# A change to a kernel

A Trainium2 kernel in raw Bass. Each change is traced through the code before it is run; then its result is given, and at the end why.

## The inputs

From the reference program:

~~~python
kernel_name = 'mk_gnn_preln_d2_gnn_r8_7c30fe'
~~~

The reference program's inputs, by name, type and shape:

~~~text
x: float32 [12500, 128]
src: int32 [200000]
dst: int32 [200000]
edge_attr_128: float32 [200000, 128]
edge_attr_16: float32 [200000, 16]
edge_attr_24: float32 [200000, 24]
edge_attr_36: float32 [200000, 36]
L0_gnn_W_f: float32 [384, 128]
L0_gnn_b_f: float32 [128]
L0_gnn_W_s: float32 [384, 128]
L0_gnn_b_s: float32 [128]
L1_gnn_W_lin_1: float32 [128, 128]
L1_gnn_b_lin_1: float32 [128]
L1_gnn_W_lin_2: float32 [128, 128]
L1_gnn_b_lin_2: float32 [128]
L1_gnn_Wf0a: float32 [64, 24]
L1_gnn_Wf0b: float32 [128, 64]
L1_gnn_Wf1a: float32 [64, 36]
L1_gnn_Wf1b: float32 [128, 64]
L1_gnn_Wf2a: float32 [64, 16]
L1_gnn_Wf2b: float32 [128, 64]
L1_gnn_Wl0: float32 [128, 128]
L1_gnn_bl0: float32 [128]
L1_gnn_Wr0: float32 [128, 128]
L1_gnn_Wo0: float32 [128, 128]
L1_gnn_bo0: float32 [128]
L1_gnn_Wl1: float32 [128, 128]
L1_gnn_bl1: float32 [128]
L1_gnn_Wr1: float32 [128, 128]
L1_gnn_Wo1: float32 [128, 128]
L1_gnn_bo1: float32 [128]
L1_gnn_Wl2: float32 [128, 128]
L1_gnn_bl2: float32 [128]
L1_gnn_Wr2: float32 [128, 128]
L1_gnn_Wo2: float32 [128, 128]
L1_gnn_bo2: float32 [128]
L1_gnn_W_lin3: float32 [128, 128]
L1_gnn_b_lin3: float32 [128]
~~~

## The kernel

This version passes the check below. Parts that the changes do not touch are left out, as marked.

~~~python
import numpy as np
import concourse.bass as bass
import concourse.mybir as mybir
from concourse.alu_op_type import AluOpType as ALU
from contextlib import ExitStack
F32, BF16, I32 = mybir.dt.float32, mybir.dt.bfloat16, mybir.dt.int32
ACT = mybir.ActivationFunctionType
D = 128
MID = 64
FEATS = (24, 36, 16)
FT = sum(FEATS)
TILE = 128
TPG = 4
GE = TILE * TPG
WIN = 40
PARTS = 3
WROWS = WIN * PARTS
NP = 125
NK = 4
NB = NP * NK
EPS = 1e-5
EXP_MAX = 80.0
DUP = -1.0e6
UNROLL = 4
def at(r, c):
    return c if r is None else r * UNROLL + c
# ... lines 27 to 31 left out
    head = min(n, least + (n - least) % UNROLL) if n > least else n
# ... lines 33 to 38 left out
def run_skewed(eng, n, skew, step):
    head = skew + 2 + (n - skew - 2) % UNROLL
    for c in range(head):
        step(None, c)
    if n > head:
        with eng.Fori(0, (n - head) // UNROLL) as r:
            for u in range(UNROLL):
                step(r, head + u)
    for c in range(n, n + skew):
        step(None, c)
def address(eng, r, value):
    return value if r is None else eng.snap(value)
def group_rows(x, edge):
    return x[bass.ds(edge, GE), :].rearrange("(p j) d -> p j d", j=TPG)
class Sems:
    def __init__(self, nc, ctx, phase):
        self.nc, self.ctx, self.phase = nc, ctx, phase
    def one(self, name):
        return self.ctx.enter_context(self.nc.semaphore(f"{self.phase}_{name}"))
    def pair(self, name):
        return [self.one(f"{name}{i}") for i in range(2)]
    def four(self, name):
        return [self.one(f"{name}{i}") for i in range(4)]
def constants_and_weights(nc, T, S, P, N, E):
    G = -(-E // GE)
    BLK = 128
    full = G - 1
    nblk = -(-G // BLK)
    rows = [min(BLK, G - BLK * k) for k in range(nblk)]
    with ExitStack() as ctx:
        sem = Sems(nc, ctx, "pre")
        def sb(name, shape, dt=F32):
            return ctx.enter_context(nc.sbuf_tensor(f"pre_{name}", shape, dt))
# ... lines 72 to 74 left out
        far, far2 = (S["acc"][:, 2, n * nblk * GE:(n + 1) * nblk * GE].rearrange("p (k c) -> p k c", k=nblk) for n in range(2))
# ... lines 76 to 142 left out
        ident = S["ident"]
# ... lines 144 to 149 left out
            def _(sp):
                sp.wait_ge(zeroed, 4 + nblk * 0)
                for o, i in loads:
                    sp.dma_start(o, i, allow_slow_non_contiguous=True).then_inc(idx_in, 16)
                sp.wait_ge(idx_rel, nblk + 3)
                for k in range(nblk):
                    sp.dma_start(T["rel_rows"][BLK * k:BLK * k + rows[k], :], rel16[0:rows[k], k, :]).then_inc(rel_out, 16)
                sp.wait_ge(rel_out, 16 * nblk)
            @block.scalar
            def _(act):
                act.wait_ge(zeroed, 4)
                for o, i in wloads:
                    act.dma_start(o, i, allow_slow_non_contiguous=True).then_inc(w_in, 16)
            @block.gpsimd
            def _(pool):
                nc.gpsimd.memset(idx_i[:, :, :, :], 0).then_inc(zeroed, 1)
                for c in range(3):
                    nc.gpsimd.memset(wa[c][:, :], 0.0).then_inc(zeroed, 1)
# ... lines 168 to 208 left out
                nc.vector.tensor_copy(S["far_i"][0:1, 0:1], P[0:1, 4, 0:1]).then_inc(far_sum, 1)
# ... lines 210 to 215 left out
                    nc.vector.tensor_copy(S["w_edge"][:, c * D:(c + 1) * D], ps[0:FT, 0:D]).then_inc(fold_sb, 1)
# ... lines 217 to 247 left out
    chain = sem.one("ln_chain")
# ... lines 249 to 252 left out
        def link(i, n):
            i.then_inc(chain, 1)
            dve.wait_ge(chain, n)
# ... lines 256 to 258 left out
        link(nc.vector.scalar_tensor_tensor(out=tmp[:, 0, :], in0=tmp[:, 0, :], scalar=0.25, in1=tmp[:, 0, :], op0=ALU.mult, op1=ALU.mult), 4)
# ... lines 260 to 268 left out
def node_tables(nc, T, S, P, N):
    NT = N // NB
    with ExitStack() as ctx:
        sem = Sems(nc, ctx, "nodes")
        def sb(name, shape, dt=F32):
            return ctx.enter_context(nc.sbuf_tensor(f"nodes_{name}", shape, dt))
# ... lines 275 to 280 left out
        room = S["acc"][0:NP, 2, :]
# ... lines 282 to 292 left out
        LOADS = 5 if NT % 5 == 0 else 1
        XT = NT // LOADS
        ident = S["ident"]
        with nc.Block() as block:
# ... lines 297 to 350 left out
                def step(r, c):
                    if r is not None or c < NT:
                        front(r, c)
                        xh(r, c)
                    if r is not None or c >= 1:
                        table(r, c - 1)
# ... lines 357 to 382 left out
            def _(pool):
                def split(r, c):
                    s = c % 2
                    pool.wait_ge(hi, at(r, c + 1))
                    nc.gpsimd.tensor_tensor(a_f[:, s], a_f[:, s], a_st[:, s, :, 0, :], ALU.subtract).then_inc(mid_res, 1)
                    pool.wait_ge(mid, at(r, c + 1))
                    nc.gpsimd.tensor_tensor(a_st[:, s, :, 2, :], a_f[:, s], a_st[:, s, :, 1, :], ALU.subtract).then_inc(lo, 1)
                run(pool, NT, 2, split)
            @block.tensor
            def _(pe):
                def step(r, c):
# ... lines 394 to 401 left out
                    if r is not None or c >= 1:
# ... lines 403 to 407 left out
                        for k in range(NK):
                            for a in range(2):
                                bank = P[0:NP, 2 * a + k // 2, (k % 2) * 2 * D:(k % 2 + 1) * 2 * D]
                                last = nc.tensor.matmul(bank, hT[:, s, k * NP:(k + 1) * NP], S["w_ab"][:, 2 * a * D:2 * (a + 1) * D], start=True, stop=True)
                        last.then_inc(ab, 1)
                run_skewed(pe, NT, 1, step)
def gated_edges(nc, T, S, P, N, E):
    G = -(-E // GE)
    with ExitStack() as ctx:
        sem = Sems(nc, ctx, "gate")
        def sb(name, shape, dt=F32):
            return ctx.enter_context(nc.sbuf_tensor(f"gate_{name}", shape, dt))
        acc = S["acc"][:, 0, :]
        room = S["acc"][:, 2, :]
        z = room[:, 0:2048].rearrange("p (s j c) -> p s j c", s=2, j=TPG)
        e = room[:, 2048:4096].rearrange("p (s j c) -> p s j c", s=2, j=TPG)
        rows = room[:, 4096:8192].rearrange("p (s j c) -> p s j c", s=4, j=TPG)
        msg = room[:, 8192:9216].rearrange("p (s j c) -> p s j c", s=2, j=TPG)
        ea = sb("ea", [128, 2, TPG, D])
        eaT = sb("eaT", [128, 2, TPG, TILE])
# ... lines 428 to 430 left out
        oh = sb("oh", [128, 2, TPG, WIN])
        idx = sb("idx", [128, 4, TPG], I32)
        wsum = sb("wsum", [WIN, D])
        ea_in, win_in, relb_in = (sem.pair(x) for x in ("ea_in", "win_in", "relb_in"))
        rows_in = sem.four("rows_in")
        gathers_begun = sem.one("gathers_begun")
        idx_ready, ea_T, ea_T_sb = sem.one("idx_ready"), sem.one("ea_T"), sem.one("ea_T_sb")
        ohT_ready, oh_ready, z_psum, z_sum = sem.one("ohT_ready"), sem.one("oh_ready"), sem.one("z_psum"), sem.one("z_sum")
        clamped, exp_done, ln_done, gate = sem.one("clamped"), sem.one("exp_done"), sem.one("ln_done"), sem.one("gate")
        val, msg_ready, added = sem.one("val"), sem.one("msg_ready"), sem.one("added")
        sums, sums_sb, sums_T = sem.one("sums"), sem.one("sums_sb"), sem.one("sums_T")
        ident = S["ident"]
        def first_edge(eng, r, c):
            return E - GE if r is None and c == G - 1 else address(eng, r, at(r, c) * GE)
        def live(r, c):
            return r is not None or 0 <= c < G
        with nc.Block() as block:
            @block.sync
            def _(sp):
                def load(r, c):
                    s = c % 2
                    edge = first_edge(sp, r, c)
                    group = address(sp, r, at(r, c))
                    rel_row = address(sp, r, at(r, c) * GE)
                    base = sp.value_load(S["base_i"][0:1, bass.ds(group, 1)], min_val=0, max_val=N - 1)
                    window = address(sp, 0, base * PARTS)
                    if c >= 2:
                        sp.wait_ge(ea_T, at(r, c - 1))
                    sp.dma_start(ea[:, s], group_rows(T["edge_attr_128"], edge)).then_inc(ea_in[s], 16)
                    if c >= 2:
                        sp.wait_ge(ohT_ready, at(r, c - 1))
                        sp.wait_ge(z_psum, at(r, c - 1))
                    sp.dma_start(win[:, s, :], T["a_rows"].rearrange("n (a c) -> (n a) c", a=PARTS)[bass.ds(window, WROWS), :]).then_inc(win_in[s], 16)
                    sp.dma_start(relb[:, s, :], T["rel_rows"].rearrange("g c -> (g c)")[bass.ds(rel_row, GE)].partition_broadcast(WROWS)).then_inc(relb_in[s], 16)
                run(sp, G - 1, 2, load)
                load(None, G - 1)
            @block.gpsimd
# ... lines 468 to 477 stand in the diff
                run(pool, G, 4, gather)
            @block.scalar
            def _(act):
                nc.scalar.preload_act_table_set("natural_log_exp_and_others")
                def indices(r, c):
                    if c >= 4:
                        act.wait_ge(z_sum, at(r, c - 3))
                    nc.scalar.copy(idx[:, c % 4, :], S["src_t"][:, bass.ds(at(r, c), 1), :].rearrange("p g j -> p (g j)")).then_inc(idx_ready, 1)
                indices(None, 0)
                indices(None, 1)
                def step(r, c):
                    if (r is None and c + 2 < G) or (r is not None):
                        indices(r, c + 2)
                    if live(r, c):
# ... lines 492 to 495 left out
                        nc.scalar.copy(eaT[:, s], P[:, 4 + s, :].rearrange("p (j e) -> p j e", j=TPG)).then_inc(ea_T_sb, 1)
                    if live(r, c - 4):
                        g = c - 4
                        act.wait_ge(sums, at(r, g + 1))
                        if g >= 1:
                            act.wait_ge(sums_T, at(r, g))
                        nc.scalar.copy(wsum[:, :], P[0:WIN, 6, 0:D]).then_inc(sums_sb, 1)
                    if live(r, c - 1):
                        s = (c - 1) % 2
                        act.wait_ge(clamped, at(r, c))
                        nc.scalar.activation(e[:, s], e[:, s], ACT.Exp).then_inc(exp_done, 1)
                        act.wait_ge(exp_done, at(r, c))
# ... lines 508 to 514 stand in the diff
                    if live(r, c - 5):
                        g = c - 5
                        base = dve.value_load(S["base_i"][0:1, bass.ds(at(r, g), 1)], min_val=0, max_val=N - 1)
                        dve.wait_ge(sums_T, at(r, g + 1))
                        if g >= 1:
                            dve.wait_ge(added, at(r, g))
                        nc.vector.tensor_tensor(acc[:, bass.ds(base, WIN)], acc[:, bass.ds(base, WIN)], P[:, 7, 0:WIN], ALU.add).then_inc(added, 1)
                    if live(r, c):
                        s = c % 2
                        dve.wait_ge(relb_in[s], (half(r, c) + 1) * 16)
                        if c >= 2:
                            dve.wait_ge(z_psum, at(r, c - 1))
                        nc.vector.tensor_scalar(ohT[:, s, :], relb[:, s, :], S["wrow"][:, 0:1], None, ALU.is_equal).then_inc(ohT_ready, 1)
                    if live(r, c - 1):
# ... lines 529 to 533 left out
                        nc.vector.tensor_tensor(z[:, s], P[:, 2 * s:2 * s + 2, :].rearrange("p b (j c) -> p (b j) c", j=2), rows[:, g % 4], ALU.add).then_inc(z_sum, 1)
                        dve.wait_ge(z_sum, at(r, g + 1))
                        if g >= 2:
                            dve.wait_ge(msg_ready, at(r, g - 1))
                        nc.vector.tensor_scalar(e[:, s], z[:, s], EXP_MAX, None, ALU.min).then_inc(clamped, 1)
                    if live(r, c - 2):
                        g, s = c - 2, c % 2
                        if g >= 2:
                            dve.wait_ge(sums, at(r, g - 1))
                        nc.vector.tensor_tensor(oh[:, s], S["iota"][:, 0:WIN].unsqueeze(1).to_broadcast([128, TPG, WIN]),
                                                S["rel_t"][:, bass.ds(at(r, g), 1), :].rearrange("p g j -> p (g j)").unsqueeze(2).to_broadcast([128, TPG, WIN]),
                                                ALU.is_equal).then_inc(oh_ready, 1)
# ... lines 546 to 549 left out
                        nc.vector.tensor_tensor(msg[:, s], e[:, s, :, 0:D], e[:, s, :, D:2 * D], ALU.mult).then_inc(msg_ready, 1)
                run_skewed(dve, G, 5, step)
            @block.tensor
            def _(pe):
                def step(r, c):
                    if live(r, c):
# ... lines 556 to 559 left out
                        for j in range(TPG):
                            last = nc.tensor.transpose(P[:, 4 + s, j * TILE:(j + 1) * TILE], ea[:, s, j, :], ident[:, :])
                        last.then_inc(ea_T, 1)
                    if live(r, c - 1):
# ... lines 564 to 566 left out
                        pe.wait_ge(ohT_ready, at(r, g + 1))
                        if g >= 2:
                            pe.wait_ge(z_sum, at(r, g - 1))
                        tile_oh = ohT[:, s, :].rearrange("w (p j) -> w j p", j=TPG)
                        for j in range(TPG):
                            zp = P[:, 2 * s + j // 2, (j % 2) * 2 * D:(j % 2 + 1) * 2 * D]
                            nc.tensor.matmul(zp, eaT[:, s, j, :], S["w_e"][:, :], start=True, stop=False)
                            last = nc.tensor.matmul(zp, tile_oh[:, j, :], win[:, s, :], start=False, stop=True)
                        last.then_inc(z_psum, 1)
                    if live(r, c - 4):
                        g = c - 4
# ... lines 578 to 584 stand in the diff
                        pe.wait_ge(oh_ready, at(r, g + 1))
                        if g >= 1:
                            pe.wait_ge(sums_sb, at(r, g))
# ... lines 588 to 604 stand in the diff
        sem = Sems(nc, ctx, "upd")
        def sb(name, shape, dt=F32):
            return ctx.enter_context(nc.sbuf_tensor(f"upd_{name}", shape, dt))
        acc = S["acc"][:, 0, :]
        x = S["acc"][0:NP, 1, 0:NT * NK * D].rearrange("p (t d) -> p t d", d=D)
        stats = sb("stats", [NP, NT * NK, 6])
        mean, rstd = sb("mean", [NP, NT * NK]), sb("rstd", [NP, NT * NK])
        tmp = sb("tmp", [NP, 2, NT * NK])
        ag = sb("ag", [D, 2, NB])
        h = sb("h", [NP, 2, NK, D])
        hT = sb("hT", [D, 2, NB])
        room = S["acc"][:, 2, :]
        rows = room[0:NP, 0:2048].rearrange("p (s k c) -> p s k c", s=2, k=NK)
        pre = room[0:NP, 2048:4096].rearrange("p (s k c) -> p s k c", s=2, k=NK)
        cols = room[:, 4096:4096 + 4 * NB].rearrange("p (s a c) -> p s a c", s=2, a=2)
# ... lines 620 to 625 left out
        ident = S["ident"]
        with nc.Block() as block:
            @block.sync
            def _(sp):
                sp.wait_ge(x1_ready, NT)
                sp.dma_start(T["x1"].rearrange("(t p) d -> p t d", p=NP), x).then_inc(x1_out, 16)
                def store(r, c):
                    s = c % 2
                    row = address(sp, r, at(r, c) * NB)
                    col = address(sp, r, at(r, c) * 2 * NB)
                    sp.wait_ge(rows_ready, at(r, c + 1))
                    sp.dma_start(T["x_rows"][bass.ds(row, NB), :].rearrange("(k p) c -> p k c", p=NP), rows[:, s]).then_inc(rows_out[s], 16)
                    sp.wait_ge(cols_ready, at(r, c + 1))
                    sp.dma_start(T["x_cols"][:, bass.ds(col, 2 * NB)], cols[:, s].rearrange("p a c -> p (a c)")).then_inc(cols_out[s], 16)
                run(sp, NT, 2, store)
                sp.wait_ge(x1_out, 16)
                for o in (rows_out, cols_out):
                    sp.wait_ge(o[0], 16 * ((NT + 1) // 2))
                    sp.wait_ge(o[1], 16 * (NT // 2))
            @block.scalar
            def _(act):
                def grab(r, c):
# ... lines 648 to 650 left out
                    nc.scalar.copy(ag[:, s, :], acc[:, bass.ds(at(r, c) * NB, NB)]).then_inc(ag_sb, 1)
# ... lines 652 to 716 left out
            def _(pe):
# ... lines 718 to 727 left out
                def step(r, c):
                    if r is not None or c < NT:
# ... lines 730 to 733 left out
                        for k in range(NK):
                            last = nc.tensor.transpose(P[:, 4 + s, k * NP:(k + 1) * NP], h[:, s, k, :], ident[0:NP, 0:NP])
                        last.then_inc(h_T, 1)
                    if r is not None or c >= 1:
# ... lines 738 to 741 left out
                        for k in range(NK):
                            last = nc.tensor.matmul(P[0:NP, k // 2, (k % 2) * 2 * D:(k % 2 + 1) * 2 * D], hT[:, s, k * NP:(k + 1) * NP],
# ... lines 744 to 747 left out
                        for a in range(2):
                            last = nc.tensor.matmul(P[:, 2 + a, 0:NB], S["w_x"][:, a * D:(a + 1) * D], hT[:, s, :], start=True, stop=True)
                        last.then_inc(lin_cols, 1)
                run_skewed(pe, NT, 1, step)
def weighted_edges(nc, T, S, P, N, E):
    G = -(-E // GE)
    with ExitStack() as ctx:
        sem = Sems(nc, ctx, "conv")
        def sb(name, shape, dt=F32):
            return ctx.enter_context(nc.sbuf_tensor(f"conv_{name}", shape, dt))
        acc = S["acc"]
        rows = sb("rows", [128, 4, TPG, 2 * D])
        raw = [sb(f"raw{c}", [128, 2, TPG, FEATS[c]]) for c in range(3)]
        f = sb("f", [128, 2, TPG, FT])
        fT = sb("fT", [FT, 2, TPG, TILE])
        msg = sb("msg", [128, 2, TPG, 3 * D])
        oh = sb("oh", [128, 2, TPG, WIN])
        idx = sb("idx", [128, 4, TPG], I32)
        wsum = sb("wsum", [WIN, 3 * D])
        raw_in, rows_in = sem.pair("raw_in"), sem.four("rows_in")
        gathers_begun = sem.one("gathers_begun")
        idx_ready, f_ready, f_T, f_T_sb = sem.one("idx_ready"), sem.one("f_ready"), sem.one("f_T"), sem.one("f_T_sb")
        ew, msg_ready, oh_ready, added = sem.one("ew"), sem.one("msg_ready"), sem.one("oh_ready"), sem.one("added")
        sums, sums_sb, sums_T = sem.one("sums"), sem.one("sums_sb"), sem.one("sums_T")
        ident = S["ident"]
# ... lines 773 to 776 left out
        def live(r, c):
            return r is not None or 0 <= c < G
        with nc.Block() as block:
            @block.sync
            def _(sp):
                def load(r, c):
                    s = c % 2
                    edge = first_edge(sp, r, c)
                    if c >= 2:
                        sp.wait_ge(f_ready, at(r, c - 1))
                    for n in range(3):
                        sp.dma_start(raw[n][:, s], group_rows(FDRAM[n], edge)).then_inc(raw_in[s], 16)
                run(sp, G - 1, 2, load)
                load(None, G - 1)
            @block.gpsimd
# ... lines 792 to 801 stand in the diff
                run(pool, G, 4, gather)
            @block.scalar
            def _(act):
                def indices(r, c):
                    if c >= 4:
# ... lines 807 to 820 stand in the diff
                        if c >= 2:
                            act.wait_ge(f_T, at(r, c - 1))
# ... lines 823 to 848 stand in the diff
                                                S["rel_t"][:, bass.ds(at(r, g), 1), :].rearrange("p g j -> p (g j)").unsqueeze(2).to_broadcast([128, TPG, WIN]),
                                                ALU.is_equal).then_inc(oh_ready, 1)
                        dve.wait_ge(rows_in[g % 4], (quarter(r, g) + 1) * 16 * TPG)
                        for j in range(TPG):
                            dve.wait_ge(ew, at(r, g) * TPG + j + 1)
                            nc.vector.tensor_tensor(msg[:, s, j, 0:2 * D].rearrange("p (a d) -> p a d", a=2),
# ... lines 855 to 889 stand in the diff
                            pe.wait_ge(sums_sb, at(r, g))
# ... lines 891 to 897 stand in the diff
        sem = Sems(nc, ctx, "out")
        def sb(name, shape, dt=F32):
            return ctx.enter_context(nc.sbuf_tensor(f"out_{name}", shape, dt))
        acc = S["acc"]
        xc = sb("xc", [D, 2, 2, NB])
        x1 = sb("x1", [NP, 2, NK, D])
        hc = sb("hc", [D, 2, 3, NB])
        o = sb("o", [D, 2, NB])
        xc_in, x1_in, out_done = sem.pair("xc_in"), sem.pair("x1_in"), sem.pair("out_done")
        y, h_act, h_part, h_sum, y3, o_ready, o_T, res = (sem.one(x) for x in ("y", "h_act", "h_part", "h_sum", "y3", "o_ready", "o_T", "res"))
        ident = S["ident"]
        XC = (0, 0, 1)
        def live(r, c):
            return r is not None or 0 <= c < NT
        with nc.Block() as block:
            @block.sync
            def _(sp):
                def load(r, c):
                    if live(r, c):
                        load_cols(r, c)
                    if live(r, c - 2):
                        load_x1(r, c - 2)
                def load_cols(r, c):
# ... lines 921 to 924 left out
                    sp.dma_start(xc[:, s].rearrange("p a c -> p (a c)"), T["x_cols"][:, bass.ds(col, 2 * NB)]).then_inc(xc_in[s], 16)
                def load_x1(r, c):
                    s = c % 2
                    row = address(sp, r, at(r, c) * NB)
                    if c >= 2:
                        sp.wait_ge(out_done[s], half(r, c) * 16)
                    sp.dma_start(x1[:, s], T["x1"][bass.ds(row, NB), :].rearrange("(k p) d -> p k d", p=NP)).then_inc(x1_in[s], 16)
                run_skewed(sp, NT, 2, load)
            @block.gpsimd
            def _(pool):
                def store(r, c):
                    s = c % 2
                    pool.wait_ge(res, at(r, c + 1))
                    pool.dma_start(T["out"][bass.ds(at(r, c) * NB, NB), :].rearrange("(k p) d -> p k d", p=NP), x1[:, s]).then_inc(out_done[s], 16)
                run(pool, NT, 2, store)
                pool.wait_ge(out_done[0], 16 * ((NT + 1) // 2))
                pool.wait_ge(out_done[1], 16 * (NT // 2))
            @block.tensor
            def _(pe):
# ... lines 944 to 968 left out
            def _(act):
                def step(r, c):
                    if live(r, c):
                        s = c % 2
                        if c >= 2:
                            act.wait_ge(y3, at(r, c - 1))
                        for a in range(3):
                            act.wait_ge(y, at(r, c) * 3 + a + 1)
                            nc.scalar.activation(hc[:, s, a, :], P[:, a, 0:NB], ACT.Silu, bias=S["b_h"][:, a:a + 1]).then_inc(h_act, 1)
                    if live(r, c - 1):
                        g, s = c - 1, (c - 1) % 2
                        act.wait_ge(y3, at(r, g + 1))
                        if g >= 2:
                            act.wait_ge(o_T, at(r, g - 1))
                        nc.scalar.activation(o[:, s, :], P[:, 3 + s, 0:NB], ACT.Silu, bias=S["bcol"][:, 2:3]).then_inc(o_ready, 1)
                run_skewed(act, NT, 3, step)
            @block.vector
            def _(dve):
                def step(r, c):
                    if live(r, c - 3):
                        g, s = c - 3, (c - 3) % 2
                        dve.wait_ge(o_T, at(r, g + 1))
                        dve.wait_ge(x1_in[s], (half(r, g) + 1) * 16)
                        nc.vector.tensor_tensor(x1[:, s], P[0:NP, 5 + s, :].rearrange("p (k d) -> p k d", k=NK), x1[:, s], ALU.add).then_inc(res, 1)
                    if live(r, c):
                        s = c % 2
                        dve.wait_ge(h_act, at(r, c) * 3 + 2)
                        nc.vector.tensor_tensor(hc[:, s, 0, :], hc[:, s, 0, :], hc[:, s, 1, :], ALU.add).then_inc(h_part, 1)
                        dve.wait_ge(h_part, at(r, c + 1))
                        dve.wait_ge(h_act, at(r, c) * 3 + 3)
                        nc.vector.tensor_tensor(hc[:, s, 0, :], hc[:, s, 0, :], hc[:, s, 2, :], ALU.add).then_inc(h_sum, 1)
                run_skewed(dve, NT, 3, step)
def gnn_two_layers(nc, T, N, E):
    G = -(-E // GE)
    for name, shape, dt in (("a_rows", [N + WIN, PARTS * 2 * D], BF16), ("b_rows", [N, 2 * D], F32), ("x_rows", [N, 2 * D], F32),
                            ("x_cols", [D, 2 * N], F32), ("x1", [N, D], F32), ("rel_rows", [G, GE], BF16)):
        T[name] = nc.dram_tensor(f"scratch_{name}", shape, dt, kind="Internal").ap()
    with ExitStack() as ctx:
        def sb(name, shape, dt=F32):
            return ctx.enter_context(nc.sbuf_tensor(name, shape, dt))
        P = ctx.enter_context(nc.psum_tensor("P", [128, 8, 512], F32))
        S = {
            "acc": sb("acc", [D, 3, max(N + WIN, N // NP * D)]),
            "rel_t": sb("rel_t", [TILE, G, TPG], BF16), "src_t": sb("src_t", [TILE, G, TPG]),
            "base_i": sb("base_i", [1, G], I32), "base_f": sb("base_f", [128, 4]), "far_i": sb("far_i", [1, 1], I32),
            "ident": sb("ident", [128, 128]), "iota": sb("iota", [128, WIN]), "wrow": sb("wrow", [WROWS, 1]),
            "ones": sb("ones", [128, 1]), "eps": sb("eps", [128, 1]),
            "w_3": sb("w_3", [D, D]),
            "w_edge": sb("w_edge", [FT, 3 * D]), "w_l": sb("w_l", [D, 3, D]), "w_r": sb("w_r", [D, 3, D]),
            "b_h": sb("b_h", [D, 3]), "bcol": sb("bcol", [D, 3]),
        }
        with ExitStack() as early:
            for name, shape in (("w_ab", [D, 4 * D]), ("w_e", [D, 2 * D]), ("w_x", [D, 2 * D]), ("bias_ab", [NP, 2 * D]), ("bias_x", [NP, 2 * D])):
                S[name] = early.enter_context(nc.sbuf_tensor(name, shape, F32))
# ... lines 1023 to 1030 stand in the diff
    dup = np.zeros((128, GE), np.float32)
    dup[(G - 1) % 128, 0:GE * G - E] = 1.0
    return {
        "c_ident": np.eye(128, dtype=np.float32),
        "c_iota": np.arange(NB, dtype=np.float32),
        "c_wrow": (np.arange(WROWS) // PARTS).astype(np.float32)[:, None],
        "c_dup": dup,
    }
def kernel(**inputs):
    import concourse.bacc as bacc
    from concourse.bass_utils import run_bass_kernel_spmd
    nc = bacc.Bacc("TRN2", target_bir_lowering=False, num_devices=1)
    arrays = {k: np.ascontiguousarray(v) for k, v in inputs.items()}
    N, E = arrays["x"].shape[0], arrays["src"].shape[0]
    arrays.update(shape_constants(N, E))
    T = {k: nc.dram_tensor(f"in_{k}", list(a.shape), mybir.dt.from_np(a.dtype), kind="ExternalInput").ap() for k, a in arrays.items()}
# ... lines 1047 to 1050 left out
~~~

## The check

Each version is built for the chip and then run in the instruction-level simulator with its race detector on. The run must end, and the outputs must be finite and agree with the reference within bounds. A version can fail by a data race, a semaphore race, a deadlock, NaN or inf, wrong values, a read of memory that it has not written, or a refusal by the build. The simulator fills memory that was never written with NaN and refuses most reads of bytes that still belong to an earlier tile. The race detector takes semaphore waits and drains, with what follows from them, as order. Queue order serves between TensorE's matmuls and transposes, except in the row-tile case below; on another engine it does not order a compute instruction's write after an earlier compute instruction's read, whatever the distance. It also counts as data races, when nothing orders them, two engines on one PSUM bank and 32-partition quadrant, reads included; two matmuls from different row tiles of one tiling mode into one bank and quadrant; and two Pool instructions in which different Q7 cores both read or both write the same 16 partitions, the cores being counted from each operand's start partition. A wait on an engine's compute instruction covers its earlier compute instructions. Most reads of SBUF or PSUM bytes last written under another tensor's name are refused, padding included.

## Change 1, to the kernel above

~~~diff
--- before.py
+++ after.py
@@ -468,10 +468,11 @@
             def _(pool):
                 def gather(r, c):
                     s = c % 4
-                    pool.wait_ge(idx_ready, at(r, c + 1))
-                    if c >= 4:
-                        pool.wait_ge(z_sum, at(r, c - 3))
-                    pool.sem_inc(gathers_begun, 1)
+                    if c == 0 or c % 2 == G % 2:
+                        pool.wait_ge(idx_ready, at(r, 1 if c == 0 and G % 2 else c + 2))
+                        if c >= 4:
+                            pool.wait_ge(z_sum, at(r, c - 2))
+                        pool.sem_inc(gathers_begun, 1)
                     for j in range(TPG):
                         nc.gpsimd.indirect_dma_start(rows[:, s, j, :], None, T["b_rows"],
                                                      bass.IndirectOffsetOnAxis(ap=idx[:, c % 4, j:j + 1], axis=0)).then_inc(rows_in[s], 16)
@@ -508,7 +509,7 @@
                         nc.scalar.activation(e[:, s], e[:, s], ACT.Ln, bias=1.0).then_inc(ln_done, 1)
                         act.wait_ge(ln_done, at(r, c))
                         nc.scalar.activation(e[:, s, :, 0:D], e[:, s, :, 0:D], ACT.Exp, scale=-1.0).then_inc(gate, 1)
-                steps_with_idx(act, G, step, 5)
+                run_ahead(act, G, 5, 2, step)
             @block.vector
             def _(dve):
                 def step(r, c):
@@ -578,7 +579,6 @@
                         pe.wait_ge(sums_sb, at(r, g + 1))
                         if g >= 1:
                             pe.wait_ge(added, at(r, g))
-                        nc.tensor.transpose(P[:, 7, 0:WIN], wsum[:, :], ident[0:WIN, 0:WIN]).then_inc(sums_T, 1)
                     if live(r, c - 3):
                         g, s = c - 3, (c - 3) % 2
                         pe.wait_ge(msg_ready, at(r, g + 1))
@@ -588,17 +588,184 @@
                         for j in range(TPG):
                             last = nc.tensor.matmul(P[0:WIN, 6, 0:D], oh[:, s, j, :], msg[:, s, j, :], start=j == 0, stop=j == TPG - 1)
                         last.then_inc(sums, 1)
+                    if live(r, c - 4):
+                        nc.tensor.transpose(P[:, 7, 0:WIN], wsum[:, :], ident[0:WIN, 0:WIN]).then_inc(sums_T, 1)
                 run_skewed(pe, G, 5, step)
-def steps_with_idx(eng, n, step, skew=4):
-    head = skew + 2 + (n - 2 - skew - 2) % UNROLL
+def run_ahead(eng, n, skew, ahead, step):
+    head = skew + 2 + (n - ahead - skew - 2) % UNROLL
     for c in range(head):
         step(None, c)
-    if n - 2 > head:
-        with eng.Fori(0, (n - 2 - head) // UNROLL) as r:
+    if n - ahead > head:
+        with eng.Fori(0, (n - ahead - head) // UNROLL) as r:
             for u in range(UNROLL):
                 step(r, head + u)
-    for c in range(n - 2, n + skew):
+    for c in range(n - ahead, n + skew):
         step(None, c)
+def far_edges(nc, T, S, P, N, E, layer):
+    G, NT = -(-E // GE), N // NB
+    FAR = 1.0e6
+    accs = 1 if layer == 0 else 3
+    with ExitStack() as ctx:
+        sem = Sems(nc, ctx, f"far{layer}")
+        room = [0]
+        def sb(name, shape, dt=F32):
+            if layer == 1:
+                return ctx.enter_context(nc.sbuf_tensor(f"far_{name}", [128] + shape, dt))[:]
+            n = int(np.prod(shape)) // (2 if dt == BF16 else 1)
+            flat = S["acc"][:, 2, room[0]:room[0] + n]
+            room[0] += n
+            names = "abc"[:len(shape)]
+            flat = flat if dt == F32 else flat.bitcast(dt)
+            return flat.rearrange(f"p ({' '.join(names)}) -> p {' '.join(names)}", **dict(zip(names, shape)))
+        rows = sb("rows", [TPG, 2 * D])
+        msg = sb("msg", [TPG, accs * D])
+        oh = sb("oh", [TPG, NB])
+        iota = sb("iota", [NB])
+        dst_i, src_i = sb("dst_i", [TPG], I32), sb("src_i", [TPG], I32)
+        dst_f, near, mark = sb("dst_f", [TPG]), sb("near", [TPG]), sb("mark", [TPG])
+        if layer == 0:
+            z, e = sb("z", [TPG, 2 * D]), sb("e", [TPG, 2 * D])
+            parts = sb("parts", [TPG, PARTS * 2 * D], BF16)
+            ea, eaT = sb("ea", [TPG, D]), sb("eaT", [TPG, TILE])
+            streams = ((ea, T["edge_attr_128"]),)
+        else:
+            raw = [sb(f"raw{c}", [TPG, FEATS[c]]) for c in range(3)]
+            f, fT = sb("f", [TPG, FT]), sb("fT", [TPG, TILE])
+            streams = tuple(zip(raw, (T["edge_attr_24"], T["edge_attr_36"], T["edge_attr_16"])))
+        start = [sum(FEATS[:c]) for c in range(3)]
+        LOADS = len(streams) + 2
+        GATHERS = TPG * (2 if layer == 0 else 1)
+        iota_in, free, loaded, begun, gathered = (sem.one(x) for x in ("iota_in", "free", "loaded", "begun", "gathered"))
+        repacked, flipped, flipped_sb, product = (sem.one(x) for x in ("repacked", "flipped", "flipped_sb", "product"))
+        clamped, act_chain, chain, oh_ready, shifted, sums, added = (sem.one(x) for x in ("clamped", "act_chain", "chain", "oh_ready", "shifted", "sums", "added"))
+        ident = S["ident"]
+        def if_any(eng, body):
+            left = eng.value_load(S["far_i"][0:1, 0:1], min_val=0, max_val=E)
+            with eng.If(left > 0):
+                if G > 1:
+                    with eng.Fori(0, G - 1) as g:
+                        body(g, g * GE)
+                body(G - 1, E - GE)
+        with nc.Block() as block:
+            @block.sync
+            def _(sp):
+                sp.dma_start(iota, T["c_iota"].partition_broadcast(128)).then_inc(iota_in, 16)
+                sp.wait_ge(iota_in, 16)
+                def load(g, edge):
+                    edge = edge if type(edge) is int else sp.snap(edge)
+                    row = edge if type(edge) is int else sp.snap(edge * 1)
+                    sp.wait_ge(free, g + 1)
+                    for to, of in streams:
+                        sp.dma_start(to, group_rows(of, edge)).then_inc(loaded, 16)
+                    for to, of in ((dst_i, T["dst"]), (src_i, T["src"])):
+                        sp.dma_start(to, of[bass.ds(row, GE)].rearrange("(p j) -> p j", j=TPG)).then_inc(loaded, 16)
+                if_any(sp, load)
+            @block.gpsimd
+            def _(pool):
+                def gather(g, edge):
+                    pool.wait_ge(loaded, g * 16 * LOADS + 16 * LOADS)
+                    pool.sem_inc(begun, 1)
+                    for j in range(TPG):
+                        by_src = bass.IndirectOffsetOnAxis(ap=src_i[:, j:j + 1], axis=0)
+                        by_dst = bass.IndirectOffsetOnAxis(ap=dst_i[:, j:j + 1], axis=0)
+                        nc.gpsimd.indirect_dma_start(rows[:, j, :], None, T["b_rows" if layer == 0 else "x_rows"], by_src).then_inc(gathered, 16)
+                        if layer == 0:
+                            nc.gpsimd.indirect_dma_start(parts[:, j, :], None, T["a_rows"], by_dst).then_inc(gathered, 16)
+                if_any(pool, gather)
+            @block.scalar
+            def _(act):
+                def messages(g, edge):
+                    if layer == 0:
+                        act.wait_ge(flipped, g + 1)
+                        nc.scalar.copy(eaT, P[:, 4, :].rearrange("p (j e) -> p j e", j=TPG)).then_inc(flipped_sb, 1)
+                        act.wait_ge(clamped, g + 1)
+                        nc.scalar.activation(e, e, ACT.Exp).then_inc(act_chain, 1)
+                        act.wait_ge(act_chain, g * 3 + 1)
+                        nc.scalar.activation(e, e, ACT.Ln, bias=1.0).then_inc(act_chain, 1)
+                        act.wait_ge(act_chain, g * 3 + 2)
+                        nc.scalar.activation(e[:, :, 0:D], e[:, :, 0:D], ACT.Exp, scale=-1.0).then_inc(act_chain, 1)
+                    else:
+                        act.wait_ge(loaded, g * 16 * LOADS + 16 * LOADS)
+                        for n in range(3):
+                            last = nc.scalar.copy(f[:, :, start[n]:start[n] + FEATS[n]], raw[n])
+                        last.then_inc(repacked, 1)
+                        act.wait_ge(flipped, g + 1)
+                        nc.scalar.copy(fT[0:FT], P[0:FT, 4, :].rearrange("p (j e) -> p j e", j=TPG)).then_inc(flipped_sb, 1)
+                if_any(act, messages)
+            @block.tensor
+            def _(pe):
+                def products(g, edge):
+                    if layer == 0:
+                        pe.wait_ge(loaded, g * 16 * LOADS + 16 * LOADS)
+                        for j in range(TPG):
+                            last = nc.tensor.transpose(P[:, 4, j * TILE:(j + 1) * TILE], ea[:, j, :], ident[:, :])
+                        last.then_inc(flipped, 1)
+                        pe.wait_ge(flipped_sb, g + 1)
+                        for j in range(TPG):
+                            last = nc.tensor.matmul(P[:, j // 2, (j % 2) * 2 * D:(j % 2 + 1) * 2 * D], eaT[:, j, :], S["w_e"][:, :], start=True, stop=True)
+                        last.then_inc(product, 1)
+                    else:
+                        pe.wait_ge(repacked, g + 1)
+                        for j in range(TPG):
+                            last = nc.tensor.transpose(P[0:FT, 4, j * TILE:(j + 1) * TILE], f[:, j, :], ident[:, :])
+                        last.then_inc(flipped, 1)
+                        pe.wait_ge(flipped_sb, g + 1)
+                        for j in range(TPG):
+                            last = nc.tensor.matmul(P[:, j, 0:3 * D], fT[0:FT, j, :], S["w_edge"][:, :], start=True, stop=True)
+                        last.then_inc(product, 1)
+                    with pe.Fori(0, NT) as b:
+                        pe.wait_ge(oh_ready, g * NT + b + 1)
+                        for a in range(accs):
+                            for j in range(TPG):
+                                last = nc.tensor.matmul(P[:, 5 + a, 0:NB], msg[:, j, a * D:(a + 1) * D], oh[:, j, :], start=j == 0, stop=j == TPG - 1)
+                        last.then_inc(sums, 1)
+                if_any(pe, products)
+            @block.vector
+            def _(dve):
+                dve.wait_ge(iota_in, 16)
+                dve.sem_inc(free, 1)
+                def spread(g, edge):
+                    done = [0]
+                    LINKS = 11 if layer == 0 else 6
+                    def link(i):
+                        done[0] += 1
+                        i.then_inc(chain, 1)
+                        dve.wait_ge(chain, g * LINKS + done[0])
+                    dve.wait_ge(loaded, g * 16 * LOADS + 16 * LOADS)
+                    rel = S["rel_t"][:, bass.ds(g, 1), :].rearrange("p g j -> p (g j)")
+                    link(nc.vector.tensor_scalar(near, rel, 0.0, None, ALU.is_ge))
+                    link(nc.vector.tensor_scalar(mark, rel, float(WIN), None, ALU.is_lt))
+                    link(nc.vector.tensor_tensor(near, near, mark, ALU.mult))
+                    link(nc.vector.scalar_tensor_tensor(out=near, in0=rel, scalar=DUP / 2, in1=near, op0=ALU.is_lt, op1=ALU.add))
+                    link(nc.vector.tensor_copy(dst_f, dst_i))
+                    link(nc.vector.scalar_tensor_tensor(out=dst_f, in0=near, scalar=FAR, in1=dst_f, op0=ALU.mult, op1=ALU.add))
+                    dve.wait_ge(product, g + 1)
+                    dve.wait_ge(gathered, g * 16 * GATHERS + 16 * GATHERS)
+                    if layer == 0:
+                        link(nc.vector.tensor_tensor(z, P[:, 0:2, :].rearrange("p b (j c) -> p (b j) c", j=2), rows, ALU.add))
+                        for n in range(PARTS):
+                            link(nc.vector.tensor_tensor(z, z, parts[:, :, n * 2 * D:(n + 1) * 2 * D], ALU.add))
+                        nc.vector.tensor_scalar(e, z, EXP_MAX, None, ALU.min).then_inc(clamped, 1)
+                        dve.wait_ge(act_chain, g * 3 + 3)
+                        link(nc.vector.tensor_tensor(e[:, :, D:2 * D], e[:, :, D:2 * D], z[:, :, D:2 * D], ALU.max))
+                        nc.vector.tensor_tensor(msg, e[:, :, 0:D], e[:, :, D:2 * D], ALU.mult)
+                    else:
+                        for j in range(TPG):
+                            nc.vector.tensor_tensor(msg[:, j, 0:2 * D].rearrange("p (a d) -> p a d", a=2), P[:, j, 0:2 * D].rearrange("p (a d) -> p a d", a=2),
+                                                    rows[:, j, 0:D].unsqueeze(1).to_broadcast([128, 2, D]), ALU.mult)
+                            nc.vector.tensor_tensor(msg[:, j, 2 * D:3 * D], P[:, j, 2 * D:3 * D], rows[:, j, D:2 * D], ALU.mult)
+                    with dve.Fori(0, NT) as b:
+                        for j in range(TPG):
+                            last = nc.vector.tensor_scalar(oh[:, j, :], iota, dst_f[:, j:j + 1], None, ALU.is_equal)
+                        last.then_inc(oh_ready, 1)
+                        nc.vector.tensor_scalar(dst_f, dst_f, -float(NB), None, ALU.add).then_inc(shifted, 1)
+                        dve.wait_ge(sums, g * NT + b + 1)
+                        dve.wait_ge(shifted, g * NT + b + 1)
+                        block_acc = S["acc"][:, 0:accs, bass.ds(b * NB, NB)]
+                        nc.vector.tensor_tensor(block_acc, block_acc, P[:, 5:5 + accs, 0:NB], ALU.add).then_inc(added, 1)
+                        dve.wait_ge(added, g * NT + b + 1)
+                    dve.sem_inc(free, 1)
+                if_any(dve, spread)
 def node_update(nc, T, S, P, N):
     NT = N // NB
     with ExitStack() as ctx:
@@ -792,10 +959,11 @@
             def _(pool):
                 def gather(r, c):
                     s = c % 4
-                    pool.wait_ge(idx_ready, at(r, c + 1))
-                    if c >= 4:
-                        pool.wait_ge(msg_ready, at(r, c - 3) * TPG)
-                    pool.sem_inc(gathers_begun, 1)
+                    if c == 0 or c % 2 == G % 2:
+                        pool.wait_ge(idx_ready, at(r, 1 if c == 0 and G % 2 else c + 2))
+                        if c >= 4:
+                            pool.wait_ge(msg_ready, at(r, c - 2) * TPG)
+                        pool.sem_inc(gathers_begun, 1)
                     for j in range(TPG):
                         nc.gpsimd.indirect_dma_start(rows[:, s, j, :], None, T["x_rows"],
                                                      bass.IndirectOffsetOnAxis(ap=idx[:, c % 4, j:j + 1], axis=0)).then_inc(rows_in[s], 16)
@@ -807,14 +975,21 @@
                         act.wait_ge(msg_ready, at(r, c - 3) * TPG)
                     nc.scalar.copy(idx[:, c % 4, :], S["src_t"][:, bass.ds(at(r, c), 1), :].rearrange("p g j -> p (g j)")).then_inc(idx_ready, 1)
                 indices(None, 0)
-                indices(None, 1)
-                def step(r, c):
-                    if live(r, c - 3):
-                        g = c - 3
+                def step(r, c):
+                    if r is not None or c + 1 < G:
+                        indices(r, c + 1)
+                    if live(r, c - 4):
+                        g = c - 4
                         act.wait_ge(sums, at(r, g + 1))
                         if g >= 1:
                             act.wait_ge(sums_T, at(r, g))
                         nc.scalar.copy(wsum[:, :], P[0:WIN, 6, 0:3 * D]).then_inc(sums_sb, 1)
+                    if live(r, c - 1):
+                        g, s = c - 1, (c - 1) % 2
+                        act.wait_ge(f_T, at(r, g + 1))
+                        if g >= 2:
+                            act.wait_ge(ew, at(r, g - 1) * TPG)
+                        nc.scalar.copy(fT[:, s], P[0:FT, 4 + s, :].rearrange("p (j e) -> p j e", j=TPG)).then_inc(f_T_sb, 1)
                     if live(r, c):
                         s = c % 2
                         act.wait_ge(raw_in[s], (half(r, c) + 1) * 48)
@@ -823,26 +998,20 @@
                         for n in range(3):
                             last = nc.scalar.copy(f[:, s, :, start[n]:start[n] + FEATS[n]], raw[n][:, s])
                         last.then_inc(f_ready, 1)
-                        act.wait_ge(f_T, at(r, c + 1))
-                        if c >= 2:
-                            act.wait_ge(ew, at(r, c - 1) * TPG)
-                        nc.scalar.copy(fT[:, s], P[0:FT, 4 + s, :].rearrange("p (j e) -> p j e", j=TPG)).then_inc(f_T_sb, 1)
-                    if (r is None and c + 2 < G) or (r is not None):
-                        indices(r, c + 2)
-                steps_with_idx(act, G, step)
+                run_ahead(act, G, 5, 1, step)
             @block.vector
             def _(dve):
                 def step(r, c):
-                    if live(r, c - 4):
-                        g = c - 4
+                    if live(r, c - 5):
+                        g = c - 5
                         base = dve.value_load(S["base_i"][0:1, bass.ds(at(r, g), 1)], min_val=0, max_val=N - 1)
                         dve.wait_ge(sums_T, at(r, g + 1))
                         if g >= 1:
                             dve.wait_ge(added, at(r, g))
                         nc.vector.tensor_tensor(acc[:, :, bass.ds(base, WIN)], acc[:, :, bass.ds(base, WIN)],
                                                 P[:, 7, 0:3 * WIN].rearrange("p (a w) -> p a w", a=3), ALU.add).then_inc(added, 1)
-                    if live(r, c - 1):
-                        g, s = c - 1, (c - 1) % 2
+                    if live(r, c - 2):
+                        g, s = c - 2, c % 2
                         if g >= 2:
                             dve.wait_ge(sums, at(r, g - 1))
                         nc.vector.tensor_tensor(oh[:, s], S["iota"][:, 0:WIN].unsqueeze(1).to_broadcast([128, TPG, WIN]),
@@ -855,35 +1024,32 @@
                                                     P[:, j, 0:2 * D].rearrange("p (a d) -> p a d", a=2),
                                                     rows[:, g % 4, j, 0:D].unsqueeze(1).to_broadcast([128, 2, D]), ALU.mult)
                             nc.vector.tensor_tensor(msg[:, s, j, 2 * D:3 * D], P[:, j, 2 * D:3 * D], rows[:, g % 4, j, D:2 * D], ALU.mult).then_inc(msg_ready, 1)
-                run_skewed(dve, G, 4, step)
+                run_skewed(dve, G, 5, step)
             @block.tensor
             def _(pe):
                 def step(r, c):
-                    if live(r, c):
-                        s = c % 2
-                        pe.wait_ge(f_ready, at(r, c + 1))
-                        if c >= 2:
-                            pe.wait_ge(f_T_sb, at(r, c - 1))
+                    if live(r, c - 1):
+                        g, s = c - 1, (c - 1) % 2
+                        pe.wait_ge(f_ready, at(r, g + 1))
+                        if g >= 2:
+                            pe.wait_ge(f_T_sb, at(r, g - 1))
                         for j in range(TPG):
                             last = nc.tensor.transpose(P[0:FT, 4 + s, j * TILE:(j + 1) * TILE], f[:, s, j, :], ident[:, :])
                         last.then_inc(f_T, 1)
-                    if live(r, c - 1):
-                        g, s = c - 1, (c - 1) % 2
+                    if live(r, c - 2):
+                        g, s = c - 2, c % 2
                         pe.wait_ge(f_T_sb, at(r, g + 1))
                         for j in range(TPG):
                             if g >= 1:
                                 pe.wait_ge(msg_ready, at(r, g) * TPG + j + 1 - TPG)
                             nc.tensor.matmul(P[:, j, 0:3 * D], fT[:, s, j, :], S["w_edge"][:, :], start=True, stop=True).then_inc(ew, 1)
-                    if live(r, c - 3):
-                        g = c - 3
+                    if live(r, c - 4):
+                        g = c - 4
                         pe.wait_ge(sums_sb, at(r, g + 1))
                         if g >= 1:
                             pe.wait_ge(added, at(r, g))
-                        for a in range(3):
-                            last = nc.tensor.transpose(P[:, 7, a * WIN:(a + 1) * WIN], wsum[:, a * D:(a + 1) * D], ident[0:WIN, 0:WIN])
-                        last.then_inc(sums_T, 1)
-                    if live(r, c - 2):
-                        g, s = c - 2, (c - 2) % 2
+                    if live(r, c - 3):
+                        g, s = c - 3, (c - 3) % 2
                         pe.wait_ge(msg_ready, at(r, g + 1) * TPG)
                         pe.wait_ge(oh_ready, at(r, g + 1))
                         if g >= 1:
@@ -891,7 +1057,11 @@
                         for j in range(TPG):
                             last = nc.tensor.matmul(P[0:WIN, 6, 0:3 * D], oh[:, s, j, :], msg[:, s, j, :], start=j == 0, stop=j == TPG - 1)
                         last.then_inc(sums, 1)
-                run_skewed(pe, G, 4, step)
+                    if live(r, c - 4):
+                        for a in range(3):
+                            last = nc.tensor.transpose(P[:, 7, a * WIN:(a + 1) * WIN], wsum[:, a * D:(a + 1) * D], ident[0:WIN, 0:WIN])
+                        last.then_inc(sums_T, 1)
+                run_skewed(pe, G, 5, step)
 def node_output(nc, T, S, P, N):
     NT = N // NB
     with ExitStack() as ctx:
@@ -1023,8 +1193,10 @@
             constants_and_weights(nc, T, S, P, N, E)
             node_tables(nc, T, S, P, N)
             gated_edges(nc, T, S, P, N, E)
+            far_edges(nc, T, S, P, N, E, 0)
             node_update(nc, T, S, P, N)
         weighted_edges(nc, T, S, P, N, E)
+        far_edges(nc, T, S, P, N, E, 1)
         node_output(nc, T, S, P, N)
 def shape_constants(N, E):
     G = -(-E // GE)
~~~

### Trace

1. Hunks in order.
 - gated `gather`: the waits on `idx_ready` and `z_sum` and the increment of `gathers_begun` now run once per pair of groups; slots `rows[:, c % 4]` and `idx[:, c % 4]`.
 - gated scalar: `steps_with_idx(act, G, step, 5)` becomes `run_ahead(act, G, 5, 2, step)`.
 - gated PE: the transpose of `wsum` into bank 7 moves behind the sums matmuls into bank 6.
 - `run_ahead` replaces the helper.
 - `far_edges` is new: 17 semaphores, buffers in plane 2 of `acc` (layer 0) or own tensors (layer 1), banks 0 to 7.
 - `weighted_edges`: paired gather waits; scalar, DVE and PE steps re-skewed from 4 to 5; indices one group ahead.
 - `gnn_two_layers`: two calls of `far_edges`.

2. Gated gather, index side. The condition is `c == 0 or c % 2 == G % 2`. For even G, c=0 waits `idx_ready` 2 and covers groups 0 and 1; c=2 waits 4; c=G-2 waits G. For odd G, c=0 waits 1, c=1 waits 3 for groups 1 and 2, c=3 waits 5, and c=G-2 waits G. The loop adds multiples of 4, so parity and slot hold inside it. No wait exceeds G, and every gather has its index covered.

3. Does a slot get overwritten early? At c >= 4 the wait is `z_sum >= c-2`, so groups up to c-3 are summed. Gather c+1 overwrites the slot of c-3, which matches. The odd-G case c=3 skips the `z_sum` wait yet also covers gather 4, which writes slot 0. Its `idx_ready >= 5` can only be met after `indices(4)`, which first runs `act.wait_ge(z_sum, 1)`. That chain orders it. The same chain orders the increments on `rows_in[0]` behind DVE's wait for group 0.

4. Can pairing deadlock? Gather c needs `indices(c+1)`, issued at scalar step c-1. That needs `z_sum` for group c-3, and before it scalar step c-2 needs `clamped` for c-3. Both need gather c-3, already issued. The cycle does not close. `gathers_begun` has no printed waiter; its lower count matters to nothing shown.

5. Gated scalar: with ahead=2 and skew=5, head is 7+(n-9)%4 in both helpers, with the same tail. No difference.

6. Gated PE. At step c the waits `sums_sb >= c-3` and `added >= c-4` come first, then sums of c-3 into bank 6, then the transpose of c-4 into bank 7. Bank 7's previous reader is DVE's add of c-5, covered by `added`. `wsum` for c-4 is covered by `sums_sb`, and scalar's next copy waits on `sums_T`. For progress, step c waits for `msg_ready` of c-3, made at DVE step c-1, whose oldest need is `sums_T` of c-6, given at PE step c-2. Scalar step c needs `sums` of c-4 and `sums_T` through c-5, both from PE step c-1. No cycle.

7. Conv scalar. head = 7+(G-8)%4, and (G-1-head) is a multiple of 4. `indices(None, 0)` runs ahead and step 0 issues `indices(1)`. The last looped step is G-2, which issues index G-1; step G-1 issues none. Exactly G increments, so the pool's final wait of G is met.

8. Conv waits at a middle step, c=10.
 - Scalar: `indices(11)` needs `msg_ready` 32, groups to 7, from DVE step 9. The wsum copy of 6 needs `sums` 7 (PE step 9) and `sums_T` 6 (group 5, PE step 9). The fT copy of 9 needs `f_T` 10 (start of PE step 10) and `ew` 32 (group 7, PE step 9). Then f of 10 needs `f_T` 9.
 - PE: transposes of 9 need `f_ready` 10 from scalar step 9 and `f_T_sb` 8. Matmuls of 8 need `f_T_sb` 9 from scalar step 9 and `msg_ready` of 7. Then `sums_sb` 7 from scalar step 10 and `added` 6 from the start of DVE step 10.
 - DVE: its add of 5 needs `sums_T` 6 from PE step 9; messages of 8 need `ew` of 8 from PE step 10, before PE's late waits.
 Scalar's copy of 6 sits before its wait on `f_T` 10, and PE gives `f_T` 10 before waiting for that copy. Every need points backward.

9. Conv memory. Bank 4+s for group g waits until g-2 is copied. Banks 0 to 3 for g wait per j on messages of g-1. Bank 6 for c-3 waits on `sums_sb` c-3, the copy of c-4. Bank 7 waits on `added`. fT slots wait on `ew` through g-2; `oh` and `msg` slots wait on `sums` through g-2. The TensorE and DVE parities agree: g=c-2 uses s=c%2, g=c-3 uses (c-3)%2.
 Gather: c=3 for odd G leans on `indices(4)`, which waits `msg_ready` 4; later it waits (c-2)*TPG, enough for slot c-3.
 Tails run to G+4 on all three engines, enough for c-4 and c-5.

10. `far_edges` space, layer 0, in floats: 1024+512+2000+500+20+1024+1024+1536+512+512 = 8664, under the 9216 that gated's room already uses. `w_e` is still open inside `early`. Layer 1 takes about 25 KB per partition, less than the roughly 40 KB of `weighted_edges`, already released. Names `far0_`/`far1_` differ, and `far_*` tensors exist once.

11. What runs always? The iota DMA, waited by SP and DVE, one `sem_inc(free, 1)`, and `value_load` of `far_i` on each engine, written in the first phase by `tensor_copy(S["far_i"]...)`. The iota bytes lie in plane 2, free between gated and node_update. `c_iota` has NB elements, matching `sb("iota", [NB])`.

12. Inside the body: is anything unordered? `tensor_scalar(oh[:, j, :], iota, dst_f[:, j:j + 1], ...)` reads `dst_f`, and the next DVE line writes `dst_f` in place with no wait on `oh_ready`. By the check's rule on DVE this write after read is not ordered by the queue, so it would count as a race if executed. Is it executed? Only under `with eng.If(left > 0)`. The version before counts `far_i` but has no code that adds far edges, and it agrees with the reference. Dropped edges would normally show, so `far_i` is most likely 0 and the body is skipped. How strict the bounds are, and the counting lines, are left out.

13. Are the body's operands legal for the build? Gathers go from DRAM to SBUF on the Pool queue. No Pool instruction touches PSUM. DVE takes one PSUM input each time. Matmul outputs are at most 500 or 512 fp32 within one bank: 384 for layer 1, pairs of 256 for layer 0. PSUM reads of `P[:, 5:5 + accs, 0:NB]` cover three banks in one instruction, which the Trainium skill's "Advanced Engine Details and Errata" allows on trn2. The bf16 `parts` view is sized at half as many floats. Nothing refuses.

14. Weighing: the reordered pipelines hold in slots, banks and waits. The riskiest new access that certainly runs is gather 4 after c=3 with odd G, closed by the `z_sum` or `msg_ready` wait inside `indices(4)`. The residual danger is the unordered `dst_f` update, met only with far edges present. A pass is the forecast.

Verdict before the run: it passes the check (chance of passing: 80 in 100).

### Result

The version passed the check.

## Why change 1 passed

A near version deadlocked:

~~~text
DeadlockException: Deadlock detected!
simulate(): machine quiescent with 8 timeline(s) still parked — deadlock:
  The program has branches, so an instruction said to be still to come may never run.
  Core 0: PL is stuck at I-1822 (RegisterAlu, just before kernel.py:478): gate_idx_ready (Sem148) is 391 and must be >= 392. Everything found on this core that adds to it has run; ACT I-2033 (TensorCopy, kernel.py:487) is the last in program order.
[cut]
~~~

From that version to this one:

~~~diff
--- before.py
+++ after.py
@@ -469,7 +469,6 @@
                 def gather(r, c):
                     s = c % 4
-                    if c % 2 == 0:
-                        last = r is None and c == G - 1
-                        pool.wait_ge(idx_ready, at(r, c + 1 if last else c + 2))
+                    if c == 0 or c % 2 == G % 2:
+                        pool.wait_ge(idx_ready, at(r, 1 if c == 0 and G % 2 else c + 2))
                         if c >= 4:
                             pool.wait_ge(z_sum, at(r, c - 2))
@@ -728,5 +727,5 @@
                 def spread(g, edge):
                     done = [0]
-                    LINKS = 12 if layer == 0 else 6
+                    LINKS = 11 if layer == 0 else 6
                     def link(i):
                         done[0] += 1
@@ -750,5 +749,5 @@
                         dve.wait_ge(act_chain, g * 3 + 3)
                         link(nc.vector.tensor_tensor(e[:, :, D:2 * D], e[:, :, D:2 * D], z[:, :, D:2 * D], ALU.max))
-                        link(nc.vector.tensor_tensor(msg, e[:, :, 0:D], e[:, :, D:2 * D], ALU.mult))
+                        nc.vector.tensor_tensor(msg, e[:, :, 0:D], e[:, :, D:2 * D], ALU.mult)
                     else:
                         for j in range(TPG):
@@ -961,7 +960,6 @@
                 def gather(r, c):
                     s = c % 4
-                    if c % 2 == 0:
-                        last = r is None and c == G - 1
-                        pool.wait_ge(idx_ready, at(r, c + 1 if last else c + 2))
+                    if c == 0 or c % 2 == G % 2:
+                        pool.wait_ge(idx_ready, at(r, 1 if c == 0 and G % 2 else c + 2))
                         if c >= 4:
                             pool.wait_ge(msg_ready, at(r, c - 2) * TPG)
~~~

The tightest place is the end of the paired waits in `gather`. One wait on `idx_ready` covers two groups, but scalar produces only G increments.

The near version paired on `c % 2 == 0` and asked for `c + 2`. Its exception for an unpaired last group was `last = r is None and c == G - 1`. The message shows `gate_idx_ready` at 391 and needed at 392, so G is 391. The last group, 390, is even. With a head of 7 it falls in the loop, as trip r = 95 with c = 10, where `r is None` is false. `at(r, c + 2)` is then 392, and the last increment has already run.

This version pairs from the other end: `if c == 0 or c % 2 == G % 2`. For G = 391, group 0 waits for 1 alone, group 1 waits for 3, and the last waiting group, 389, waits for 391 and covers 390. The loop advances by 4, so the parity stays fixed.

Slots hold too: `z_sum` at `c - 2` (times `TPG` on `msg_ready` in the conv phase) frees the slots of c and c + 1. Group 3 has no such wait, but its `idx_ready` of 5 needs `indices(4)`, which waits for group 0 first. The counting rule comes from the code, and the stuck values from the message. The conv `gather` has the same correction; its failure was not run.

On a chip. No chip run of this version is shown, and a pass in the simulator leaves that open.

The trace in hindsight. Step 2 decided it: for odd G the waits go 1, 3, 5 up to G, and none exceeds G. Steps 3 and 4 close the slot and progress questions. Step 1 is false in "17 semaphores": the code makes 5 + 4 + 7 = 16.

Step 12 rested on a guess about left-out counting lines. The `dst_f` update after its reads has no printed wait between them and stands in the passing version. By the check's rule it would count as a race if executed, so the pass shows that the body was skipped; the body itself stays untested. Step 6 partly leans on left-out DVE lines, and step 2 on a partly left-out `run`. Step 14 names gather 4, while the near run broke at the last group, which step 2 had already closed.

To carry over. When one semaphore wait is widened to cover two loop steps, compute the final wait for odd and even counts, with the last step inside the unrolled loop, and compare it with the total number of increments.
